# A change to a kernel

A Trainium2 kernel in raw Bass. Each change is traced through the code before it is run; then its result is given, and at the end why.

## The inputs

From the reference program:

~~~python
kernel_name = 'mk_flamingo_gated_d1_seqx_r2_65f1e9'
~~~

The reference program's inputs, by name, type and shape:

~~~text
x: float32 [8, 512, 512]
ctx_1024: float32 [8, 512, 512]
g_xattn: float32 [1]
g_ffn: float32 [1]
L0_xattn_w_igate: float32 [4, 1536]
L0_xattn_b_igate: float32 [4]
L0_xattn_w_fgate: float32 [4, 1536]
L0_xattn_b_fgate: float32 [4]
L0_xattn_ln_weight: float32 [512]
L0_ffn_Wg: float32 [8, 512]
L0_ffn_W1: float32 [8, 512, 2048]
L0_ffn_b1: float32 [8, 2048]
L0_ffn_W2: float32 [8, 2048, 512]
L0_ffn_b2: float32 [8, 512]
~~~

## The kernel

This version passes the check below. Parts that the changes do not touch are left out, as marked.

~~~python
from contextlib import ExitStack
import concourse.bass as bass
from concourse import mybir
F32 = mybir.dt.float32
F32R = mybir.dt.float32r
I32 = mybir.dt.int32
ALU = mybir.AluOpType
ACT = mybir.ActivationFunctionType
AX = mybir.AxisListType
P = 128
B, S, D = 8, 512, 512
NH = 4
DH = D // NH
ST = S // P
KT = D // P
E = 8
HID = 2048
HT = HID // P
TOK = B * S
# ... lines 20 to 27 left out
assert HI == CT * NC and CW <= 512 and CAP <= HI * RT
PAD = P
NQ = TOPK * TT
LN_EPS = 1e-5
# ... lines 32 to 38 stand in the diff
ROUND = 1.5 * 2 ** 23
START = 3
class Chain:
    def __init__(self, engine, signal, turn=0, per_turn=0):
        self.engine, self.sem, self.turn, self.per_turn, self.n = engine, signal, turn, per_turn, 0
# ... lines 44 to 46 left out
        self.engine.wait_ge(self.sem, self.turn * self.per_turn + self.n)
    def closed(self):
        assert self.n == self.per_turn, (self.sem, self.n)
def build(nc, x, ctx_in, g_xattn, g_ffn, w_ig, b_ig, w_fg, b_fg, ln_w, w_router, w1, b1, w2, b2, out):
# ... lines 51 to 57 stand in the diff
    with stack:
        def sb(name, shape, dt=F32, where=stack):
            return where.enter_context(nc.sbuf_tensor(name, shape, dt))
        def sem(name):
            return stack.enter_context(nc.semaphore(name))
        PS = stack.enter_context(nc.psum_tensor("PS", [P, 8, 512], F32))
        ident = sb("ident", [P, P])
# ... lines 65 to 67 left out
        a_mem = ExitStack()
        ones = sb("ones", [P, S], F32, a_mem)
# ... lines 70 to 79 left out
        base = sb("base", [P, NQ, E], F32, a_mem)
        rb = sb("rb", [P, 8, NQ], F32, a_mem)
        row_f = sb("row_f", [P, E * HI], F32, a_mem)
        b_mem = a_mem.enter_context(ExitStack())
        one_lo = sb("one_lo", [P, 2, QG, P], F32, b_mem)
        one_hi = sb("one_hi", [P, 2, QG, E * HI], F32, b_mem)
# ... lines 86 to 105 stand in the diff
        heads = [sb(f"heads{p}", [P, ST, NH, VW], F32, a_mem) for p in range(2)]
        x_back = sb("x_back", [P, ST, D], F32, a_mem)
        xn = sb("xn", [P, ST, D], F32, a_mem)
        xnT = sb("xnT", [P, KT, S], F32, a_mem)
        x_front = sb("x_front", [P, ST, D], F32, a_mem)
        qn = sb("qn", [P, ST, D], F32, a_mem)
        vs = [sb(f"vs{p}", [P, ST, NH, VW], F32, a_mem) for p in range(2)]
        setup_mem = a_mem.enter_context(ExitStack())
        wload = sb("wload", [GR, 3 * D], F32, setup_mem)
        rload = sb("rload", [E, D], F32, setup_mem)
        bload = sb("bload", [E * HT, P], F32, setup_mem)
        setup_mem.close()
# ... lines 118 to 124 stand in the diff
        h_raw = sb("h_raw", [P, 3, CW])
        h_hi = sb("h_hi", [P, 3, CW], F32R)
        h_lo = sb("h_lo", [P, 3, CW], F32R)
# ... lines 128 to 137 left out
        const_in = sem("const_in")
# ... lines 139 to 142 left out
        v_setup = sem("v_setup")
# ... lines 144 to 148 left out
        q_made = sem("q_made")
        front_turned = sem("front_turned")
        front_copied = sem("front_copied")
# ... lines 152 to 166 stand in the diff
        scores_made = sem("scores_made")
        scored = sem("scored")
        head_summed = sem("head_summed")
# ... lines 170 to 212 left out
        weight_copied = sem("weight_copied")
        V, A, G, T = nc.vector, nc.scalar, nc.gpsimd, nc.tensor
        N_CONST = 9
# ... lines 216 to 222 stand in the diff
        SCORE_ORDER = [0, 1, 3, 2]
        MADE = [1, 3, 3, 4]
        READ = [-3, -1, -1, 0]
        NEEDED = [1, 2, 4, 4]
        score_ps = [PS[:, SCORE, 0:S], PS[:, SCORE + 1, 0:S - P], PS[:, SCORE + 2, 0:S - 2 * P],
                    PS[:, SCORE + 1, S - P:S]]
        def near(b, step):
            return (b[0], b[1] + step)
        def at(b, each, more):
            return b[0] * (2 * each) + (b[1] * each + more)
        def at_own(b, each, more):
            return b[0] * each + (b[1] // 2 * each + more)
        def number(b):
            return b[0] * 2 + b[1]
        EARLY, MIDDLE = range(0, HT // 2), range(HT // 2, HT - 4)
        LATE = range(HT - 4, HT)
        LAST_BATCH = (0, B - 1)
        def one_hot(out, width, which):
            return nc.vector.tensor_tensor(out, iota_p[:, 0:width].rearrange("p (o c) -> p o c", o=1).to_broadcast([P, QG, width]),
                                           which.rearrange("p (q o) -> p q o", o=1).to_broadcast([P, QG, width]), ALU.is_equal)
        def times_value(ops, g, a):
            value = rb[:, 6 + a, g * QG:(g + 1) * QG].rearrange("p (q o) -> p q o", o=1).to_broadcast([P, QG, E * HI])
            return ops.tensor_tensor(hi_vals[:, g % 2, :, a, :], one_hi[:, g % 2, :, :], value, ALU.mult)
        def residual(engine, ops, b):
# ... lines 247 to 249 left out
            for t in range(ST):
                ins = ops.tensor_tensor(xn[:, t, :].rearrange("p (h c) -> p h c", h=NH), heads[b[1] % 2][:, t, :, 0:DH],
                                        gvec[:, :].rearrange("p (h c) -> p h c", h=NH), ALU.mult)
# ... lines 253 to 255 left out
            for t in range(ST):
                ins = ops.tensor_tensor(x_back[:, t, :], x_back[:, t, :], xn[:, t, :], ALU.add)
            ins.then_inc(x1_made, 1)
        def there(b):
            return not isinstance(b[0], int) or 0 <= b[1] < B
# ... lines 261 to 271 left out
        def wait_past(eng, signal, value):
            if not isinstance(value, int) or value > 0:
                eng.wait_ge(signal, value)
        def wait_apart(eng, signal, value):
            if isinstance(value, int):
                return wait_past(eng, signal, value)
            eng.wait_ge(signal, value)
            eng.sem_inc(passed, 1)
# ... lines 280 to 287 left out
        def raw_w1(j):
            return raw[:, (j // 2) % 2, 0:2 * D].rearrange("p (k c) -> p k c", k=KT)[:, :, (j % 2) * P:(j % 2 + 1) * P]
# ... lines 290 to 293 left out
        def _(sp):
            def load_front(b):
                wait_apart(sp, q_made, at(b, 4, 0))
                sp.dma_start(x_front[:, :, :], x_rows[number(b)]).then_inc(x_front_in, 16)
            def load_ctx(b):
                p = b[1] % 2
                wait_apart(sp, head_summed, at(b, 4, -4))
                for t in range(ST):
                    sp.dma_start(vs[p][:, t, :, 0:DH], ctx_rows[number(b), t]).then_inc(ctx_in_sb[p], 16)
# ... lines 303 to 316 stand in the diff
            def store_xn(b):
                wait_apart(sp, xn_made, at(b, 1, 1))
                sp.dma_start(xn_rows[number(b)], xn[:, :, :]).then_inc(xn_stored, 16)
            def slot(b):
                ahead, front, back = near(b, 2), near(b, 1), near(b, -1)
                if there(front):
                    load_ctx(front)
                if there(ahead):
                    load_front(ahead)
                if there(back):
# ... lines 327 to 341 stand in the diff
            sp.dma_start(tanh_f[:, :], g_ffn.partition_broadcast(P)).then_inc(const_in, 16)
            sp.dma_start(gvec[:, :], ln_w.partition_broadcast(P)).then_inc(const_in, 16)
            sp.dma_start(xn_dram[TOK:TOK + PAD, :], zeros[:, :]).then_inc(xn_stored, 16)
            sp.dma_start(out[TOK:TOK + PAD, :], zeros[:, :]).then_inc(x1_stored, 16)
            for b in range(-1, 2):
                slot((0, b))
            with sp.Fori(0, (B - 4) // 2) as i:
                slot((i, 2))
                slot((i, 3))
            for b in range(B - 2, B):
                slot((0, b))
            def load_weights(e, g, wait):
                if wait is not None:
                    wait_apart(sp, w_ready, wait)
                sp.dma_start(raw[:, g % 2, 0:2 * D].rearrange("p (k c) -> p k c", k=KT),
                             w1[e].rearrange("(k p) n -> p k n", p=P)[:, :, 2 * g * P:(2 * g + 2) * P]).then_inc(raw_in[g % 2], 16)
                sp.dma_start(raw[:, g % 2, 2 * D:4 * D].rearrange("p (j n) -> p j n", j=2),
# ... lines 359 to 365 left out
            def load_b2(e):
                wait_apart(sp, y_taken, START + e * HI)
                sp.dma_start(b2_row[:, :], b2[e].partition_broadcast(P)).then_inc(b2_in, 16)
            with sp.Fori(0, E - 1) as e:
# ... lines 370 to 373 left out
            sp.wait_ge(y_added, 16 * HI * E)
            sp.wait_ge(x1_stored, 16 * (B + 1))
            sp.wait_ge(xn_stored, 16 * (B + 1))
            sp.wait_ge(const_in, 16 * N_CONST)
        @block.gpsimd
# ... lines 379 to 385 stand in the diff
            G.affine_select(out=ident[:, :], in_=ones[:, 0:P], compare_op=ALU.is_equal, fill=0.0, base=0,
                            pattern=[[-1, P]], channel_multiplier=1).then_inc(pool_const, 1)
            for p in range(2):
# ... lines 389 to 395 stand in the diff
                   allow_small_or_imprecise_dtypes=True)
            G.iota(token[:, :].rearrange("p (k t) -> p k t", k=TOPK), pattern=[[0, TOPK], [P, TT]], base=-TOK,
                   channel_multiplier=1, allow_small_or_imprecise_dtypes=True)
            G.iota(pad_row[:, :], pattern=[[0, 1]], base=TOK, channel_multiplier=1,
                   allow_small_or_imprecise_dtypes=True).then_inc(pool_const, 1)
            def mask(b, h):
                wait_apart(pool, decay_made, at(b, 4, h + 1))
                diag = decay[h % 2][:, :, :].rearrange("p t s -> p (t s)")
                diag = bass.AP(diag.tensor, diag.offset, [list(diag.ap[0]), [S + P, ST], [1, P]])
                G.affine_select(out=diag, in_=diag, compare_op=ALU.is_ge, fill=0.0, base=0,
                                pattern=[[0, ST], [1, P]], channel_multiplier=-1).then_inc(decay_masked, 1)
            def slot(b):
# ... lines 408 to 410 left out
                if there(near(b, -1)):
                    residual(pool, G, near(b, -1))
# ... lines 413 to 417 left out
            with pool.Fori(0, (B - 4) // 2) as i:
                slot((i, 2))
                slot((i, 3))
            for b in range(B - 2, B):
                slot((0, b))
            def first_rests(tiles):
                for j in tiles:
                    pool.wait_ge(w_upper, j + 1)
                    G.tensor_tensor(w_lo[:, w_at(j), 0:D].rearrange("p (k c) -> p k c", k=KT), raw_w1(j),
                                    w_hi[:, w_at(j), 0:D].bitcast(F32).rearrange("p (k c) -> p k c", k=KT), ALU.subtract)
                    G.tensor_tensor(w_lo[:, w_at(j), D:2 * D], raw_w2(j), w_hi[:, w_at(j), D:2 * D].bitcast(F32), ALU.subtract)\
# ... lines 429 to 431 left out
            for g in range(NQ // QG):
                pool.wait_ge(one_hi_made, g + 1)
                times_value(G, g, 0).then_inc(rows_spread, 1)
            pool.wait_ge(table_made, 2)
            pool.wait_ge(xn_stored, 16 * (B + 1))
            pool.wait_ge(x1_stored, 16 * (B + 1))
            pool.wait_ge(const_in, 16 * N_CONST)
            def gather(rows, ring, free):
                if free is not None:
                    wait_apart(pool, rows_turned, free)
                G.indirect_dma_start(out=gathered[0:RT, ring, :], out_offset=None, in_=xn_dram[:, :],
                                     in_offset=bass.IndirectOffsetOnAxis(ap=rows[0:RT, :], axis=0)
                                     ).then_inc(row_in[ring], 16)
            def add_rows(e, u, ordered=True):
# ... lines 446 to 448 left out
                G.indirect_dma_start(out=out[:, :], out_offset=bass.IndirectOffsetOnAxis(ap=rows_add[u % CT][0:RT, :], axis=0),
                                     in_=y_out[0:RT, u % CT, :], in_offset=None, compute_op=ALU.add,
# ... lines 451 to 454 left out
            def expert(e, last):
# ... lines 456 to 458 left out
                G.tensor_copy(rows_turn[:, 0:turns], slot_row[:, bass.ds(e * HI + CT, turns)]).then_inc(turn_rows_copied, 1)
# ... lines 460 to 467 left out
                pool.sem_inc(rows_free, 1)
# ... lines 469 to 472 left out
        def _(pe):
            pe.wait_ge(const_in, 16 * N_CONST)
            pe.wait_ge(pool_const, 4)
            for k in range(3 * KT):
                T.transpose(PS[:, 0, k * GR:(k + 1) * GR], wload[:, k * P:(k + 1) * P], ident[0:GR, 0:GR])
            for k in range(KT):
                T.transpose(PS[:, 1, k * E:(k + 1) * E], rload[:, k * P:(k + 1) * P], ident[0:E, 0:E])
            T.transpose(PS[:, 2, 0:P], bload[:, :], ident[:, :]).then_inc(weights_turned, 1)
            pe.wait_ge(consts_ready, 1)
            def turn_front(b, pos):
# ... lines 483 to 485 left out
                elif t == 0:
                    pe.wait_ge(ctx_in_sb[p], at_own(b, 64, 64))
# ... lines 488 to 490 left out
                for k in range(KT):
                    rows = qn[:, t, k * P:(k + 1) * P] if pos < ST else vs[p][:, t, k, 0:DH]
                    ins = T.transpose(PS[:, TURN + pos % 2, k * P:(k + 1) * P], rows, ident[:, :])
                ins.then_inc(front_turned, 1)
# ... lines 495 to 513 stand in the diff
                    wait_past(pe, scored, at(b, 16, 4 * h + READ[place]))
                    T.matmul(score_ps[t], kT[p][:, h, t * P:(t + 1) * P], qT[p][:, h, t * P:S],
                             start=True, stop=True).then_inc(scores_made, 1)
            def outputs(b, h):
                p = b[1] % 2
                wait_past(pe, head_copied, at(b, 4, h))
                for s in range(ST):
                    pe.wait_ge(scored, at(b, 16, 4 * h + NEEDED[s]))
                    for t in range(s + 1):
                        ins = T.matmul(head_ps[:, s, 0:DH + 1], decay[h % 2][:, t, s * P:(s + 1) * P],
                                       vs[p][:, t, h, 0:DH + 1], start=(t == 0), stop=(t == s))
                ins.then_inc(head_summed, 1)
            def columns_before(b, more):
                return min(b[1] + more, B) if isinstance(b[0], int) else at(b, 1, more)
# ... lines 528 to 534 stand in the diff
                    ins = T.transpose(back_ps(t, spread)[:, k * P:(k + 1) * P], xn[:, t, k * P:(k + 1) * P], ident[:, :])
                ins.then_inc(back_turned, 1)
            def router_products(b):
                pe.wait_ge(back_copied, START + at(b, 4, 4))
                pe.wait_ge(front_copied, min(b[1] + 4, B) * 8 if isinstance(b[0], int) else at(b, 8, 32))
                pe.wait_ge(logits_copied, START + at(b, 1, 0))
                for k in range(KT):
                    ins = T.matmul(PS[0:E, TURN + 1, :], wrouter[:, k, :], xnT[:, k, :], start=(k == 0), stop=(k == KT - 1))
                ins.then_inc(router_summed, 1)
            def turn_logits(b):
                wait_apart(pe, router_copied, at(b, 1, 1))
                for t in range(ST):
                    ins = T.transpose(logit_ps[:, t, :], logit_rows[:, t * P:(t + 1) * P], ident[0:E, 0:E])
                ins.then_inc(logits_made, 1)
            def slot(b):
                front, last = near(b, 1), near(b, -2)
                def turns(kind, *positions):
                    for t in positions:
                        if kind == "q" and there(front):
                            turn_front(front, t)
                        if kind == "ctx" and there(front):
                            turn_front(front, ST + t)
                        if kind == "x1" and there(last):
# ... lines 558 to 571 left out
                    outputs(b, 0)
                turns("ctx", 0, 1, 2, 3)
                if there(front):
# ... lines 575 to 581 stand in the diff
                    scores(b, 3)
                    outputs(b, 2)
# ... lines 584 to 590 stand in the diff
                    scores(front, 0)
            for b in range(-2, 2):
                slot((0, b))
            with pe.Fori(0, (B - 4) // 2) as i:
                slot((i, 2))
                slot((i, 3))
            for b in range(B - 2, B + 2):
# ... lines 598 to 600 left out
            T.matmul(PS[:, 0, :], upper[:, :], flat, start=True, stop=True)
            T.matmul(PS[:, 1, :], ones[:, 0:P], flat, start=True, stop=True).then_inc(ranks_made, 1)
            for q in range(NQ):
# ... lines 604 to 606 left out
                T.matmul(PS[:, 2, 0:2 * E * HI], one_lo[:, q // QG % 2, q % QG, :], hi_vals[:, q // QG % 2, q % QG, :, :].rearrange("p a h -> p (a h)"),
                         start=(q == 0), stop=(q == NQ - 1)).then_inc(onehot_used, 1)
            def turn_rows(t, bank, landed, copied):
# ... lines 610 to 612 left out
                for k in range(KT):
                    ins = T.transpose(PS[:, XB + bank, k * P:k * P + RT], gathered[0:RT, t, k * P:(k + 1) * P], ident[0:RT, 0:RT])
# ... lines 615 to 618 left out
            def first_layer(e, n):
# ... lines 620 to 626 left out
                for k in range(KT):
                    for a, (w, v) in enumerate(((w_hi, x_hi), (w_hi, x_lo), (w_lo, x_hi))):
                        ins = T.matmul(PS[:, HB + n % 3, 0:CW], w[:, w_at(j), k * P:(k + 1) * P], v[:, c, k, :],
                                       start=(k == 0 and a == 0), stop=(k == KT - 1 and a == 2))
                ins.then_inc(h_summed, 1)
            def expert(e, last):
                def second_layer(n):
                    c, j = divmod(n, HT)
                    pe.wait_ge(h_split, e * STEPS + (n + 1))
                    for t in range(CT):
                        if j == 0:
                            pe.wait_ge(y_taken, START + e * HI + (CT * (c - 1) + t + 1))
                        for a, (h, w) in enumerate(((h_hi, w_hi), (h_hi, w_lo), (h_lo, w_hi))):
                            ins = T.matmul(PS[0:RT, YB + t, :], h[:, n % 3, t * RT:(t + 1) * RT], w[:, w_at(j), D:2 * D],
# ... lines 641 to 657 left out
        def _(act):
            def seed(kind, b, chain):
                n = (ST, ST * NH, ST)[kind]
                act.wait_ge(var_made[kind], at(b, 1, 1))
                chain(A.activation(small[kind][:, 3, 0:n], small[kind][:, 2, 0:n], ACT.Ln))
                A.activation(small[kind][:, 3, 0:n], small[kind][:, 3, 0:n], ACT.Exp, scale=-0.5).then_inc(seed_made[kind], 1)
            def copy_front(b, pos):
                dst = (qT, kT)[pos // ST][b[1] % 2][:, :, (pos % ST) * P:(pos % ST + 1) * P]
                act.wait_ge(front_turned, at(b, 8, pos + 1))
                if pos == 0:
                    wait_past(act, head_summed, at(b, 4, -4))
                A.copy(dst, PS[:, TURN + pos % 2, :].rearrange("p (k c) -> p k c", k=KT)).then_inc(front_copied, 1)
            def softplus(b, chain):
# ... lines 671 to 689 stand in the diff
                A.copy(heads[b[1] % 2][:, :, h, 0:DH + 1], head_ps[:, :, 0:DH + 1]).then_inc(head_copied, 1)
            def copy_back(b, t, spread):
                act.wait_ge(back_turned, START + at(b, 4, t + 1))
                if t == 0:
                    act.wait_ge(logits_made, START + at(b, 1, 0))
                A.copy(xnT[:, :, t * P:(t + 1) * P], back_ps(t, spread).rearrange("p (k c) -> p k c", k=KT)).then_inc(back_copied, 1)
            def copy_router(b):
                act.wait_ge(router_summed, at(b, 1, 1))
                act.wait_ge(logits_made, START + at(b, 1, 0))
                A.copy(logit_rows[:, :], PS[0:E, TURN + 1, :]).then_inc(router_copied, 1)
            def slot(b, chain):
                ahead, front, back, last = near(b, 2), near(b, 1), near(b, -1), near(b, -2)
                def copies(kind, *positions):
                    for t in positions:
                        if kind == "q" and there(front):
                            copy_front(front, t)
                        if kind == "ctx" and there(front):
                            copy_front(front, ST + t)
                        if kind == "x1" and there(last):
# ... lines 709 to 718 left out
                copies("x1", 2, 3)
                if there(b):
                    copy_head(b, 0)
# ... lines 722 to 728 stand in the diff
                    softplus(front, chain)
                if there(b):
                    copy_head(b, 1)
# ... lines 732 to 739 left out
                if there(front):
                    exponentials(front, 0)
            fixed = Chain(act, a_setup)
            A.preload_act_table_set("natural_log_exp_and_others")
            slot((0, -2), fixed)
            act.wait_ge(const_in, 16 * N_CONST)
            A.activation(tanh_x[:, :], tanh_x[:, :], ACT.Tanh)
            A.activation(tanh_f[:, :], tanh_f[:, :], ACT.Tanh).then_inc(tanh_made, 1)
            A.preload_act_table_set("natural_log_exp_and_others")
            for b in range(-1, 2):
                slot((0, b), fixed)
            with act.Fori(0, (B - 4) // 2) as i:
# ... lines 752 to 755 left out
            for b in range(B - 2, B):
                slot((0, b), fixed)
            def upper_x(c, t, bank, turned):
                act.wait_ge(rows_turned, turned)
                A.copy(x_hi[:, c, :, t * RT:(t + 1) * RT],
                       PS[:, XB + bank, :].rearrange("p (k c) -> p k c", k=KT)[:, :, 0:RT]).then_inc(x_upper, 1)
            def upper_w(j, raw_arrived, free=None):
# ... lines 763 to 767 left out
                A.copy(w_hi[:, w_at(j), 0:D].rearrange("p (k c) -> p k c", k=KT), raw_w1(j))
                A.copy(w_hi[:, w_at(j), D:2 * D], raw_w2(j)).then_inc(w_upper, 1)
# ... lines 770 to 772 left out
            act.wait_ge(head_summed, NH * B)
# ... lines 774 to 784 left out
            A.activation(prob[:, :, :], prob[:, :, :], ACT.Exp).then_inc(b_exp, 1)
            first_w(EARLY[6:])
            act.wait_ge(x1_stored, 16 * (B + 1))
            act.wait_ge(xn_stored, 16 * (B + 1))
            act.wait_ge(logits_copied, START + B)
# ... lines 790 to 794 left out
            def hidden(e, n):
                if n % STEPS == 0:
                    if n > 0:
                        act.wait_ge(h_upper, e * STEPS + n)
                    A.copy(b1_now[:, :], b1_all[:, bass.ds(e * HT + n // STEPS * HT, HT)]).then_inc(b1_copied, 1)
# ... lines 800 to 803 left out
                A.activation(h_raw[:, n % 3, :], PS[:, HB + n % 3, 0:CW], ACT.Gelu, bias=b1_now[:, n % HT:n % HT + 1])
                A.activation(h_hi[:, n % 3, :], PS[:, HB + n % 3, 0:CW], ACT.Gelu,
                             bias=b1_now[:, n % HT:n % HT + 1]).then_inc(h_upper, 1)
# ... lines 807 to 819 left out
            with act.Fori(0, E - 1) as e:
                expert(e, False)
            expert(E - 1, True)
# ... lines 823 to 829 stand in the diff
                chain(V.tensor_tensor(w, y, v, ALU.mult))
                chain(V.tensor_tensor(w, w, y, ALU.mult))
                chain(V.tensor_scalar(w, w, -0.5, 1.5, ALU.mult, ALU.add))
                chain(V.tensor_tensor(y, y, w, ALU.mult))
            def row_stats(kind, src, chain):
                for t in range(ST):
                    ins = V.bn_stats(stats[kind][:, t, :], src[:, t, :])
                chain(ins)
                dve.sem_inc(passed, 1)
                mv = small[kind][:, 0:2, 0:ST].rearrange("p a t -> p t a")
                for t in range(ST):
                    ins = V.bn_aggr(mv[:, t, :], stats[kind][:, t, :])
                chain(ins)
                V.tensor_scalar(small[kind][:, 2, 0:ST], small[kind][:, 1, 0:ST], LN_EPS, None, ALU.add).then_inc(var_made[kind], 1)
            def normalise(kind, t, dst, src):
                return V.tensor_scalar(dst[:, t, :], src[:, t, :], small[kind][:, 0, t:t + 1], small[kind][:, 3, t:t + 1],
                                       ALU.subtract, ALU.mult)
# ... lines 847 to 849 left out
            def front_norm(b, chain):
                newton(0, b, ST, chain)
                wait_past(dve, front_turned, at(b, 8, -4))
                for t in range(ST):
# ... lines 854 to 881 stand in the diff
                    dve.wait_ge(scores_made, at(b, 16, 4 * h + MADE[place]))
                    d = decay[h % 2][:, t, t * P:S]
                    V.scalar_tensor_tensor(d, score_ps[t], SCORE_SCALE, d, ALU.mult, ALU.mult).then_inc(scored, 1)
            NHT = ST * NH
            def head_plane(k):
                return small[1][:, k, :]
            def back_stats(b, chain):
                hs, st = heads[b[1] % 2], stats[1]
                dve.wait_ge(head_copied, at(b, 4, 4))
                for t in range(ST):
                    for h in range(NH):
                        ins = V.bn_stats(st[:, t * NH + h, :], hs[:, t, h, 0:DH])
                chain(ins)
                dve.wait_ge(expneg_made, at(b, 1, 1))
                sums = hs[:, :, :, DH]
                r = head_plane(5).rearrange("p (t h) -> p t h", t=ST)
                V.scalar_tensor_tensor(r, sums, -1.0, sums, ALU.mult, ALU.max)
                V.tensor_tensor(head_plane(6), st[:, :, 1], st[:, :, 4], ALU.add)
                V.tensor_tensor(head_plane(7), st[:, :, 1], st[:, :, 4], ALU.subtract)
                chain(V.tensor_tensor(head_plane(8), st[:, :, 2], st[:, :, 5], ALU.add))
                V.tensor_tensor(r, r, expneg[b[1] % 2][:, :, :], ALU.max)
                V.tensor_scalar(head_plane(6), head_plane(6), 0.5, None, ALU.mult)
                chain(V.scalar_tensor_tensor(head_plane(7), head_plane(7), 0.25, head_plane(7), ALU.mult, ALU.mult))
                V.tensor_scalar(head_plane(5), head_plane(5), NORM_EPS, None, ALU.add)
                chain(V.scalar_tensor_tensor(head_plane(7), head_plane(8), 1.0 / DH, head_plane(7), ALU.mult, ALU.add))
                chain(V.reciprocal(head_plane(5), head_plane(5)))
                chain(V.tensor_tensor(head_plane(7), head_plane(7), head_plane(5), ALU.mult))
                chain(V.tensor_tensor(head_plane(7), head_plane(7), head_plane(5), ALU.mult))
                V.tensor_scalar(head_plane(2), head_plane(7), LN_EPS, None, ALU.add).then_inc(var_made[1], 1)
            def back_norm(b, chain):
                hs = heads[b[1] % 2]
                newton(1, b, NHT, chain)
                chain(V.tensor_tensor(head_plane(9), head_plane(3), head_plane(5), ALU.mult))
                for t in range(ST):
                    for h in range(NH):
                        k = t * NH + h
                        ins = V.tensor_scalar(hs[:, t, h, 0:DH], hs[:, t, h, 0:DH], small[1][:, 6, k:k + 1], small[1][:, 9, k:k + 1],
                                              ALU.subtract, ALU.mult)
# ... lines 920 to 932 left out
            def slot(b, chain):
                ahead, front, back, last = near(b, 2), near(b, 1), near(b, -1), near(b, -2)
# ... lines 935 to 938 left out
                if there(back):
                    back_norm(back, chain)
                if there(b):
# ... lines 942 to 960 stand in the diff
                    copy_logits(last)
            slot((0, -2), link)
            dve.wait_ge(weights_turned, 1)
            wt = PS[:, 0, 0:3 * KT * GR].rearrange("p (k g) -> p k g", g=GR)
            link(V.tensor_copy(wgate[:, :, :], wt[:, 0:2 * KT, :]))
            link(V.tensor_tensor(wgate[:, KT:2 * KT, :], wgate[:, KT:2 * KT, :], wt[:, 2 * KT:3 * KT, :], ALU.add))
            link(V.tensor_copy(wrouter[:, :, :], PS[:, 1, 0:KT * E].rearrange("p (k e) -> p k e", e=E)))
            link(V.tensor_copy(b1_all[:, :], PS[:, 2, 0:P]))
            dve.wait_ge(tanh_made, 1)
            link(V.tensor_scalar(gvec[:, :], gvec[:, :], 1.0, tanh_x[:, 0:1], ALU.add, ALU.mult))
            dve.sem_inc(consts_ready, 1)
# ... lines 972 to 974 left out
            with dve.Fori(0, (B - 4) // 2) as i:
                chain = Chain(dve, v_chain, i, 2 * V_SLOT)
# ... lines 977 to 979 left out
            for b in range(B - 2, B):
# ... lines 981 to 990 left out
            dve.wait_ge(logits_copied, START + B)
            def over_e(v, n):
                return v.rearrange("p (q o) -> p q o", o=1).to_broadcast([P, n, E])
            link(V.tensor_reduce(rb[:, 1, 0:TT], logits[:, :, :], AX.X, ALU.max))
            V.tensor_tensor(prob[:, :, :], logits[:, :, :], over_e(rb[:, 1, 0:TT], TT), ALU.subtract).then_inc(b_sub, 1)
            dve.wait_ge(b_exp, 1)
            link(V.tensor_reduce(rb[:, 1, 0:TT], prob[:, :, :], AX.X, ALU.add))
            link(V.reciprocal(rb[:, 1, 0:TT], rb[:, 1, 0:TT]))
            link(V.tensor_tensor(prob[:, :, :], prob[:, :, :], over_e(rb[:, 1, 0:TT], TT), ALU.mult))
            for k in range(TOPK):
# ... lines 1001 to 1004 left out
                link(V.tensor_tensor(work[:, q0:q1, :], work[:, q0:q1, :], first, ALU.mult))
                link(V.tensor_reduce(rb[:, 2, q0:q1], work[:, q0:q1, :], AX.X, ALU.max))
                link(V.tensor_tensor(chosen[:, q0:q1, :], first, over_e(rb[:, 2, q0:q1], TT), ALU.is_equal))
                if k == 0:
                    link(V.scalar_tensor_tensor(prob[:, :, :], chosen[:, q0:q1, :], -2.0, prob[:, :, :], ALU.mult, ALU.add))
            dve.sem_inc(choice_made, 1)
            dve.wait_ge(ranks_made, 1)
            link(V.tensor_copy(work[:, :, :], PS[:, 1, :].rearrange("p (q e) -> p q e", e=E)))
            for ex in range(E):
                ins = V.tensor_tensor_scan(base[:, :, ex], ones[:, 0:NQ], work[:, :, ex], 0.0, ALU.mult, ALU.add)
            link(ins)
            link(V.tensor_tensor(base[:, :, :], base[:, :, :], work[:, :, :], ALU.subtract))
            link(V.tensor_tensor(base[:, :, :], base[:, :, :], PS[:, 0, :].rearrange("p (q e) -> p q e", e=E), ALU.add))
            link(V.tensor_tensor(base[:, :, :], base[:, :, :], chosen[:, :, :], ALU.mult))
            link(V.tensor_reduce(rb[:, 3, :], base[:, :, :], AX.X, ALU.add))
            link(V.tensor_scalar(rb[:, 4, :], rb[:, 3, :], 1.0 / RT, 0.5 / RT - 0.5, ALU.mult, ALU.add))
            link(V.tensor_scalar(rb[:, 4, :], rb[:, 4, :], ROUND, None, ALU.add))
            link(V.tensor_scalar(rb[:, 4, :], rb[:, 4, :], -ROUND, None, ALU.add))
            link(V.scalar_tensor_tensor(rb[:, 5, :], rb[:, 4, :], -float(RT), rb[:, 3, :], ALU.mult, ALU.add))
            link(V.tensor_scalar(rb[:, 2, :], rb[:, 2, :], -float(HI), float(E * HI), ALU.mult, ALU.add))
            link(V.tensor_tensor(rb[:, 4, :], rb[:, 4, :], rb[:, 2, :], ALU.add))
            link(V.tensor_scalar(rb[:, 3, :], rb[:, 3, :], float(CAP), DROPPED, ALU.is_ge, ALU.mult))
            link(V.tensor_tensor(rb[:, 4, :], rb[:, 4, :], rb[:, 3, :], ALU.add))
            V.tensor_tensor(rb[:, 6, :], token[:, :], rb[:, 5, :], ALU.subtract)
            link(V.tensor_scalar(rb[:, 7, :], top, tanh_f[:, 0:1], None, ALU.mult))
# ... lines 1030 to 1039 left out
            V.tensor_copy(slot_weight[:, :], PS[:, 2, E * HI:2 * E * HI]).then_inc(table_made, 1)
# ... lines 1041 to 1047 left out
            def rest_of_x(c, t, bank, count):
                dve.wait_ge(x_upper, count)
                V.tensor_tensor(x_lo[:, c, :, t * RT:(t + 1) * RT], PS[:, XB + bank, :].rearrange("p (k c) -> p k c", k=KT)[:, :, 0:RT],
                                x_hi[:, c, :, t * RT:(t + 1) * RT].bitcast(F32), ALU.subtract).then_inc(x_ready, 1)
            dve.wait_ge(x1_stored, 16 * (B + 1))
            dve.wait_ge(xn_stored, 16 * (B + 1))
# ... lines 1054 to 1059 left out
            def expert(e, last):
# ... lines 1061 to 1063 left out
                def take(c):
                    for t in range(CT):
# ... lines 1066 to 1073 left out
                        V.tensor_tensor(y_out[0:RT, t, :], PS[0:RT, YB + t, :], b2_row[0:RT, :], ALU.add).then_inc(y_taken, 1)
                def weigh_rows(c):
                    for t in range(CT):
# ... lines 1077 to 1079 left out
                        V.tensor_scalar(y_out[0:RT, t, :], y_out[0:RT, t, :], weight_now[0:RT, u:u + 1], None,
                                        ALU.mult).then_inc(y_ready, 1)
# ... lines 1082 to 1120 left out
~~~

## The check

Each version is built for the chip and then run in the instruction-level simulator with its race detector on. The run must end, and the outputs must be finite and agree with the reference within bounds. A version can fail by a data race, a semaphore race, a deadlock, NaN or inf, wrong values, a read of memory that it has not written, or a refusal by the build. The simulator fills memory that was never written with NaN and refuses most reads of bytes that still belong to an earlier tile.

## Change 1, to the kernel above

~~~diff
--- before.py
+++ after.py
@@ -32,7 +32,7 @@
 NORM_EPS = 1e-6
 SCORE_SCALE = float(DH) ** -0.5
 VW = DH + 2
-GR = 36
+GR = 2 * NH
 DROPPED = 1000.0
 LOWEST = -3.0e38
 QG = 8
@@ -51,7 +51,7 @@
     x_rows = x.rearrange("b (t p) d -> b p t d", p=P)
     ctx_rows = ctx_in.rearrange("b (t p) (h c) -> b t p h c", p=P, h=NH)
     xn_dram = nc.dram_tensor("xn_rows", (TOK + PAD, D), F32, kind="Internal").ap()
-    negmax_dram = nc.dram_tensor("negmax_rows", (B, NH * S), F32, kind="Internal").ap()
+    maxima_dram = nc.dram_tensor("maxima_rows", (B, NH * S), F32, kind="Internal").ap()
     out_rows = out[0:TOK, :].rearrange("(b t p) d -> b p t d", b=B, p=P)
     xn_rows = xn_dram[0:TOK, :].rearrange("(b t p) d -> b p t d", b=B, p=P)
     stack = ExitStack()
@@ -86,20 +86,20 @@
         hi_vals = sb("hi_vals", [P, 2, QG, 2, E * HI], F32, b_mem)
         b_mem.close()
         zeros = sb("zeros", [P, D], F32, a_mem)
-        gate_bias = sb("gate_bias", [GR, 1], F32, a_mem)
+        gate_bias = sb("gate_bias", [P, GR], F32, a_mem)
+        not_after = sb("not_after", [P, P], F32, a_mem)
         tanh_x = sb("tanh_x", [P, 1], F32, a_mem)
         wrouter = sb("wrouter", [P, KT, E], F32, a_mem)
         wgate = sb("wgate", [P, 2 * KT, GR], F32, a_mem)
         gvec = sb("gvec", [P, D], F32, a_mem)
-        g_f = sb("g_f", [NH, S], F32, a_mem)
-        g_i = sb("g_i", [NH, S], F32, a_mem)
-        g_t = sb("g_t", [NH, S], F32, a_mem)
-        g_cum = sb("g_cum", [NH, S], F32, a_mem)
+        g_pre = sb("g_pre", [P, ST, GR], F32, a_mem)
+        g_t = sb("g_t", [P, ST, NH], F32, a_mem)
+        g_log = sb("g_log", [P, ST, NH], F32, a_mem)
+        g_cum = sb("g_cum", [P, ST, NH], F32, a_mem)
         g_max = sb("g_max", [NH, S], F32, a_mem)
-        g_rows = sb("g_rows", [GR, S], F32, a_mem)
-        g_neg = sb("g_neg", [NH, S], F32, a_mem)
         logit_rows = sb("logit_rows", [E, S], F32, a_mem)
-        cols = [sb(f"cols{p}", [P, ST, GR], F32, a_mem) for p in range(2)]
+        cols = [sb(f"cols{p}", [P, ST, NH], F32, a_mem) for p in range(2)]
+        top_log = [sb(f"top_log{p}", [P, ST, NH], F32, a_mem) for p in range(2)]
         expneg = [sb(f"expneg{p}", [P, ST, NH], F32, a_mem) for p in range(2)]
         stats = [sb(f"stats{k}", [P, (ST, ST * NH, ST)[k], 6], F32, a_mem) for k in range(3)]
         small = [sb(f"small{k}", [P, 10, ST * NH], F32, a_mem) for k in range(3)]
@@ -118,7 +118,7 @@
         qT = [sb(f"qT{p}", [P, KT, S], F32, a_mem) for p in range(2)]
         kT = [sb(f"kT{p}", [P, KT, S], F32, a_mem) for p in range(2)]
         decay = [sb(f"decay{p}", [P, ST, S], F32, a_mem) for p in range(2)]
-        negmax = [sb(f"negmax{p}", [P, NH, S], F32, a_mem) for p in range(2)]
+        maxima = [sb(f"maxima{p}", [P, NH, S], F32, a_mem) for p in range(2)]
         a_mem.close()
         x_hi = sb("x_hi", [P, NC, KT, CW], F32R)
         x_lo = sb("x_lo", [P, NC, KT, CW], F32R)
@@ -152,15 +152,17 @@
         back_turned = sem("back_turned")
         back_copied = sem("back_copied")
         gates_made = sem("gates_made")
-        gates_taken = sem("gates_taken")
         abs_made = sem("abs_made")
         softplus_made = sem("softplus_made")
-        negrow_made = sem("negrow_made")
-        negrow_out = sem("negrow_out")
-        negmax_in = [sem(f"negmax_in{p}") for p in range(2)]
-        gate_rows_made = sem("gate_rows_made")
+        logs_made = sem("logs_made")
+        sums_made = sem("sums_made")
+        rows_made = sem("rows_made")
+        max_made = sem("max_made")
+        max_out = sem("max_out")
+        max_turned = sem("max_turned")
+        top_made = sem("top_made")
+        maxima_in = [sem(f"maxima_in{p}") for p in range(2)]
         cols_made = sem("cols_made")
-        cols_copied = sem("cols_copied")
         expneg_made = sem("expneg_made")
         decay_made = sem("decay_made")
         decay_masked = sem("decay_masked")
@@ -216,7 +218,9 @@
         TURN, GATE, SCORE, HEAD = 0, 2, 3, 6
         places = PS[:, HEAD:HEAD + 2, :].rearrange("p b (s c) -> p (b s) c", s=2)
         head_ps = places[:, :, 0:VW]
-        cols_ps = PS[:, GATE, 0:ST * GR].rearrange("p (t g) -> p t g", t=ST)
+        gates_ps = PS[:, GATE, 0:ST * GR].rearrange("p (t g) -> p t g", t=ST)
+        sums_ps = PS[:, GATE, 32:32 + ST * NH].rearrange("p (t h) -> p t h", t=ST)
+        max_ps = PS[:, GATE, 64:64 + ST * NH].rearrange("p (t h) -> p t h", t=ST)
         logit_ps = PS[:, TURN + 1, 0:ST * E].rearrange("p (t e) -> p t e", t=ST)
         def back_ps(t, spread):
             return PS[:, (GATE, SCORE, SCORE + 1, SCORE + 2)[t] if spread else GATE, :]
@@ -303,14 +307,14 @@
             def load_back(b):
                 wait_apart(sp, x1_stored, at(b, 16, 16))
                 sp.dma_start(x_back[:, :, :], x_rows[number(b)]).then_inc(x_back_in, 16)
-            def spread_negmax(b):
+            def spread_maxima(b):
                 p = b[1] % 2
-                wait_apart(sp, negrow_made, at(b, 1, 1))
-                sp.dma_start(negmax_dram[number(b)].rearrange("(h s) -> h s", h=NH), g_neg[:, :]).then_inc(negrow_out, 16)
-                wait_apart(sp, negrow_out, at(b, 16, 16))
+                wait_apart(sp, max_made, at(b, 1, 1))
+                sp.dma_start(maxima_dram[number(b)].rearrange("(h s) -> h s", h=NH), g_max[:, :]).then_inc(max_out, 16)
+                wait_apart(sp, max_out, at(b, 16, 16))
                 wait_apart(sp, decay_made, at(b, 4, -4))
-                sp.dma_start(negmax[p][:, :, :].rearrange("q h s -> q (h s)"),
-                             negmax_dram[number(b)].partition_broadcast(P)).then_inc(negmax_in[p], 16)
+                sp.dma_start(maxima[p][:, :, :].rearrange("q h s -> q (h s)"),
+                             maxima_dram[number(b)].partition_broadcast(P)).then_inc(maxima_in[p], 16)
             def store_x1(b):
                 wait_apart(sp, x1_made, START + at(b, 1, 1))
                 sp.dma_start(out_rows[number(b)], x_back[:, :, :]).then_inc(x1_stored, 16)
@@ -327,15 +331,15 @@
                     load_back(back)
                     store_x1(back)
                 if there(front):
-                    spread_negmax(front)
+                    spread_maxima(front)
                 if there(back):
                     store_xn(back)
             slot((0, -2))
             sp.wait_ge(pool_const, 1)
             sp.dma_start(wload[0:NH, :], w_fg).then_inc(const_in, 16)
-            sp.dma_start(wload[32:32 + NH, :], w_ig).then_inc(const_in, 16)
-            sp.dma_start(gate_bias[0:NH, :], b_fg.rearrange("(h o) -> h o", o=1)).then_inc(const_in, 16)
-            sp.dma_start(gate_bias[32:32 + NH, :], b_ig.rearrange("(h o) -> h o", o=1)).then_inc(const_in, 16)
+            sp.dma_start(wload[NH:GR, :], w_ig).then_inc(const_in, 16)
+            sp.dma_start(gate_bias[:, 0:NH], b_fg.partition_broadcast(P)).then_inc(const_in, 16)
+            sp.dma_start(gate_bias[:, NH:GR], b_ig.partition_broadcast(P)).then_inc(const_in, 16)
             sp.dma_start(rload[:, :], w_router).then_inc(const_in, 16)
             sp.dma_start(bload[:, :], b1.rearrange("e (j p) -> (e j) p", p=P)).then_inc(const_in, 16)
             sp.dma_start(tanh_x[:, :], g_xattn.partition_broadcast(P)).then_inc(const_in, 16)
@@ -379,7 +383,6 @@
         def _(pool):
             for s in from_start:
                 pool.sem_inc(s, START)
-            G.memset(wload[:, :], 0.0)
             G.memset(zeros[:, :], 0.0).then_inc(pool_const, 1)
             G.memset(ones[:, :], 1.0).then_inc(pool_const, 1)
             pool.wait_ge(pool_const, 2)
@@ -389,7 +392,8 @@
                 G.memset(vs[p][:, :, :, DH:VW], 1.0)
             G.affine_select(out=upper[:, :], in_=ones[:, 0:P], compare_op=ALU.is_gt, fill=0.0, base=0,
                             pattern=[[1, P]], channel_multiplier=-1)
-            G.memset(g_rows[:, :], 0.0)
+            G.affine_select(out=not_after[:, :], in_=ones[:, 0:P], compare_op=ALU.is_ge, fill=0.0, base=0,
+                            pattern=[[1, P]], channel_multiplier=-1)
             G.iota(iota_e[:, :, :], pattern=[[0, NQ], [-1, E]], base=E, channel_multiplier=0,
                    allow_small_or_imprecise_dtypes=True)
             G.iota(iota_p[:, :], pattern=[[1, P]], base=0, channel_multiplier=0,
@@ -495,19 +499,31 @@
             def gate_products(b):
                 p = b[1] % 2
                 pe.wait_ge(front_copied, at(b, 8, 8))
-                wait_past(pe, gates_taken, at(b, 1, 0))
+                wait_past(pe, top_made, at(b, 1, 0))
                 if b[1] >= 2:
                     pe.wait_ge(back_copied, START + at(b, 4, -8))
-                for k in range(2 * KT):
-                    src = qT[p][:, k, :] if k < KT else kT[p][:, k - KT, :]
-                    ins = T.matmul(PS[0:GR, GATE, :], wgate[:, k, :], src, start=(k == 0), stop=(k == 2 * KT - 1))
+                for t in range(ST):
+                    for k in range(2 * KT):
+                        src = (qT[p] if k < KT else kT[p])[:, k % KT, t * P:(t + 1) * P]
+                        ins = T.matmul(gates_ps[:, t, :], src, wgate[:, k, :], start=(k == 0), stop=(k == 2 * KT - 1))
                 ins.then_inc(gates_made, 1)
-            def gate_columns(b):
-                wait_apart(pe, gate_rows_made, at(b, 1, 1))
-                wait_apart(pe, cols_copied, at(b, 1, 0))
+            def gate_sums(b):
+                pe.wait_ge(logs_made, at(b, 1, 1))
+                T.matmul(sums_ps, not_after[:, :], g_log[:, :, :], start=True, stop=False)
+                for t in range(ST - 1):
+                    earlier = g_log[:, t:t + 1, :].to_broadcast([P, ST - 1 - t, NH])
+                    ins = T.matmul(sums_ps[:, t + 1:ST, :], ones[:, 0:P], earlier, start=False, stop=(t == ST - 2))
+                ins.then_inc(sums_made, 1)
+            def turn_gates(b):
+                pe.wait_ge(cols_made, at(b, 1, 1))
                 for t in range(ST):
-                    ins = T.transpose(cols_ps[:, t, :], g_rows[:, t * P:(t + 1) * P], ident[0:GR, 0:GR])
-                ins.then_inc(cols_made, 1)
+                    ins = T.transpose(PS[0:NH, GATE, t * P:(t + 1) * P], cols[b[1] % 2][:, t, :], ident[:, :])
+                ins.then_inc(rows_made, 1)
+            def turn_maxima(b):
+                wait_apart(pe, max_made, at(b, 1, 1))
+                for t in range(ST):
+                    ins = T.transpose(max_ps[:, t, :], g_max[:, t * P:(t + 1) * P], ident[0:NH, 0:NH])
+                ins.then_inc(max_turned, 1)
             def scores(b, h):
                 p = b[1] % 2
                 for place, t in enumerate(SCORE_ORDER):
@@ -528,7 +544,7 @@
             def turn_back(b, t, spread):
                 pe.wait_ge(xn_made, at(b, 1, 1))
                 if t == 0:
-                    pe.wait_ge(cols_copied, columns_before(b, 3))
+                    pe.wait_ge(top_made, columns_before(b, 3))
                 if t == 0 or not spread:
                     pe.wait_ge(back_copied, START + at(b, 4, t))
                 for k in range(KT):
@@ -575,7 +591,12 @@
                     gate_products(front)
                 if there(b):
                     scores(b, 2)
+                if there(front):
+                    gate_sums(front)
+                if there(b):
                     outputs(b, 1)
+                if there(front):
+                    turn_gates(front)
                 if there(last) and there(b):
                     router_products(last)
                 if there(b):
@@ -584,7 +605,7 @@
                 if there(last) and there(b):
                     turn_logits(last)
                 if there(front):
-                    gate_columns(front)
+                    turn_maxima(front)
                 if there(b):
                     outputs(b, 3)
                 if there(front):
@@ -671,19 +692,19 @@
                 act.wait_ge(abs_made, at(b, 1, 1))
                 chain(A.activation(g_t[:, :], g_t[:, :], ACT.Exp, scale=-1.0))
                 A.activation(g_t[:, :], g_t[:, :], ACT.Ln, bias=1.0).then_inc(softplus_made, 1)
-            def exp_negmax(b):
-                act.wait_ge(cols_copied, at(b, 1, 1))
+            def exp_top(b):
+                act.wait_ge(top_made, at(b, 1, 1))
                 wait_past(act, x1_made, START + at(b, 1, -1))
-                A.activation(expneg[b[1] % 2][:, :, :], cols[b[1] % 2][:, :, 32:32 + NH], ACT.Exp).then_inc(expneg_made, 1)
+                A.activation(expneg[b[1] % 2][:, :, :], top_log[b[1] % 2][:, :, :], ACT.Exp, scale=-1.0).then_inc(expneg_made, 1)
             def exponentials(b, h):
                 p = b[1] % 2
                 if h == 0:
-                    act.wait_ge(cols_copied, at(b, 1, 1))
-                    act.wait_ge(negmax_in[p], at_own(b, 16, 16))
+                    act.wait_ge(cols_made, at(b, 1, 1))
+                    act.wait_ge(maxima_in[p], at_own(b, 16, 16))
                 wait_past(act, head_summed, at(b, 4, h - 1))
                 for t in range(ST):
-                    ins = A.activation(decay[h % 2][:, t, t * P:S], negmax[p][:, h, t * P:S], ACT.Exp,
-                                       bias=cols[p][:, t, h:h + 1])
+                    ins = A.activation(decay[h % 2][:, t, t * P:S], maxima[p][:, h, t * P:S], ACT.Exp,
+                                       bias=cols[p][:, t, h:h + 1], scale=-1.0)
                 ins.then_inc(decay_made, 1)
             def copy_head(b, h):
                 act.wait_ge(head_summed, at(b, 4, h + 1))
@@ -722,7 +743,7 @@
                 copies("ctx", 0, 1, 2, 3)
                 if there(b):
                     exponentials(b, 2)
-                    exp_negmax(b)
+                    exp_top(b)
                 if there(ahead):
                     seed(0, ahead, chain)
                 if there(front):
@@ -823,7 +844,7 @@
         @block.vector
         def _(dve):
             link = Chain(dve, v_setup)
-            V_SLOT = 29
+            V_SLOT = 26
             def newton(kind, b, n, chain):
                 v, y, w = (small[kind][:, k, 0:n] for k in (2, 3, 4))
                 dve.wait_ge(seed_made[kind], at(b, 1, 1))
@@ -854,28 +875,27 @@
                     normalise(0, t, qn, x_front).then_inc(q_made, 1)
             def gates_first(b, chain):
                 dve.wait_ge(gates_made, at(b, 1, 1))
-                gates = PS[:, GATE, :]
-                V.tensor_scalar(g_f[:, :], gates[0:NH, :], gate_bias[0:NH, 0:1], None, ALU.add)
-                chain(V.tensor_scalar(g_i[:, :], gates[32:32 + NH, :], gate_bias[32:32 + NH, 0:1], None, ALU.add))
-                dve.sem_inc(gates_taken, 1)
-                V.scalar_tensor_tensor(g_t[:, :], g_f[:, :], -1.0, g_f[:, :], ALU.mult, ALU.max).then_inc(abs_made, 1)
-            def gates_second(b, chain):
+                bias = gate_bias[:, :].rearrange("p (o g) -> p o g", o=1).to_broadcast([P, ST, GR])
+                chain(V.tensor_tensor(g_pre[:, :, :], gates_ps, bias, ALU.add))
+                f = g_pre[:, :, 0:NH]
+                V.scalar_tensor_tensor(g_t[:, :, :], f, -1.0, f, ALU.mult, ALU.max).then_inc(abs_made, 1)
+            def gate_logs(b):
                 dve.wait_ge(softplus_made, at(b, 1, 1))
-                chain(V.scalar_tensor_tensor(g_f[:, :], g_f[:, :], 0.0, g_t[:, :], ALU.min, ALU.subtract))
-                chain(V.tensor_tensor_scan(g_cum[:, :], ones[0:NH, :], g_f[:, :], 0.0, ALU.mult, ALU.add))
-                chain(V.tensor_tensor(g_i[:, :], g_i[:, :], g_cum[:, :], ALU.subtract))
-                chain(V.tensor_tensor_scan(g_max[:, :], ones[0:NH, :], g_i[:, :], LOWEST, ALU.mult, ALU.max))
-                wait_past(dve, negrow_out, at(b, 16, 0))
-                wait_past(dve, cols_made, at(b, 1, 0))
-                V.tensor_scalar(g_neg[:, :], g_max[:, :], -1.0, None, ALU.mult).then_inc(negrow_made, 1)
-                V.tensor_copy(g_rows[0:NH, :], g_i[:, :])
-                V.scalar_tensor_tensor(g_rows[32:32 + NH, :], g_cum[:, :], -1.0, g_max[:, :], ALU.mult, ALU.subtract)\
-                    .then_inc(gate_rows_made, 1)
-            def gate_columns(b):
-                dve.wait_ge(cols_made, at(b, 1, 1))
+                V.scalar_tensor_tensor(g_log[:, :, :], g_pre[:, :, 0:NH], 0.0, g_t[:, :, :], ALU.min, ALU.subtract)\
+                    .then_inc(logs_made, 1)
+            def gate_columns(b, chain):
+                dve.wait_ge(sums_made, at(b, 1, 1))
                 wait_past(dve, decay_made, at(b, 4, -4))
+                V.tensor_tensor(cols[b[1] % 2][:, :, :], g_pre[:, :, NH:GR], sums_ps, ALU.subtract).then_inc(cols_made, 1)
+                chain(V.tensor_copy(g_cum[:, :, :], sums_ps))
+            def gate_maxima(b):
+                dve.wait_ge(rows_made, at(b, 1, 1))
+                wait_past(dve, max_out, at(b, 16, 0))
+                V.tensor_tensor_scan(g_max[:, :], ones[0:NH, :], PS[0:NH, GATE, :], LOWEST, ALU.mult, ALU.max).then_inc(max_made, 1)
+            def gate_tops(b):
+                dve.wait_ge(max_turned, at(b, 1, 1))
                 wait_past(dve, expneg_made, at(b, 1, -1))
-                V.tensor_copy(cols[b[1] % 2][:, :, :], cols_ps).then_inc(cols_copied, 1)
+                V.tensor_tensor(top_log[b[1] % 2][:, :, :], g_cum[:, :, :], max_ps, ALU.add).then_inc(top_made, 1)
             def weigh(b, h):
                 dve.wait_ge(decay_masked, at(b, 4, h + 1))
                 for place, t in enumerate(SCORE_ORDER):
@@ -942,19 +962,24 @@
                     weigh(b, 1)
                 if there(ahead):
                     front_stats(ahead, chain)
+                if there(front):
+                    gates_first(front, chain)
+                if there(ahead):
                     front_norm(ahead, chain)
                 if there(front):
-                    gates_first(front, chain)
+                    gate_logs(front)
                 if there(b):
                     weigh(b, 2)
                 if there(front):
-                    gates_second(front, chain)
+                    gate_columns(front, chain)
                 if there(back):
                     second_stats(back, chain)
+                if there(front):
+                    gate_maxima(front)
                 if there(b):
                     weigh(b, 3)
                 if there(front):
-                    gate_columns(front)
+                    gate_tops(front)
                 if there(back):
                     second_norm(back, chain)
                 if there(last):
~~~

### Trace

1. The diff in order, without judgement.
 - `GR` goes from 36 to `2 * NH` = 8; the DRAM scratch is renamed.
 - `gate_bias` becomes [P, 8] and `not_after` is added. The `g_*` tiles become [P, ST, ..], except `g_max` [4, 512]. `cols` is [P, ST, 4], and `top_log` is new.
 - `negmax` is renamed `maxima`. The semaphores are replaced by `logs_made`, `sums_made`, `rows_made`, `max_made`, `max_out`, `max_turned`, `top_made` and `maxima_in`.
 - In bank GATE (2), `gates_ps` takes columns 0..31, `sums_ps` 32..47 and `max_ps` 64..79.
 - SP: `spread_maxima` and the constant loads. Pool: two memsets go and one `affine_select` comes.
 - PE: `gate_products` by t, `gate_sums`, `turn_gates`, `turn_maxima`, and a `turn_back` wait on `top_made`.
 - ACT: `exp_top`, and `scale=-1.0` in `exponentials`.
 - DVE: `V_SLOT` 29 to 26, five gate functions and a new slot order.

2. Constants. Are `wload` and `gate_bias` fully written without the memset? `wload[0:NH]` and `wload[NH:GR]` cover all 8 partitions. The two broadcasts cover columns 0..3 and 4..7 on 128 partitions. The loads are two for `wload`, two for `gate_bias`, then rload, bload, tanh_x, tanh_f and gvec, which is 9 = `N_CONST`. The increments of `pool_const` are zeros, ones, ident and pad_row, four in all, and neither removed memset carried one. `not_after` is issued before the pad_row iota. Each Q7 core takes its instructions in order, so the fourth increment also covers `not_after`, and `pe.wait_ge(pool_const, 4)` closes this.

3. The chain count. Removed links: one in the old `gates_first` and four in `gates_second`, five in all. Added: one in `gates_first` and one in `gate_columns`. 29 - 5 + 2 = 26, equal to `V_SLOT`. The count agrees.

4. Accumulation in bank GATE. Does `start=True` for t = 1 harm group t = 0? The Trainium skill's PSUM page says that the first matmul's flag clears written bits over the bank and leaves data. Group 0 has finished its eight matmuls by then, so its values stay. In `gate_sums` the first matmul writes all 16 columns and sets their bits. The later ones add to tiles t+1..3 (12, 8, 4 columns). Tile s thus holds its own prefix plus the totals of tiles 0..s-1, which is the cumulative sum. The moving operand repeats `g_log` with step 0, a read only. Finding: the arithmetic is right.

5. Gate reads. `gates_first` has one PSUM input and one SBUF input, a legal pair for VectorE. PE reaches `gate_sums` only after `logs_made`, which follows `softplus_made`, `abs_made` and the chained read of `gates_ps`. That read and the sums write are ordered.

6. `gate_columns` against `turn_gates`. The DVE lines are:
 `V.tensor_tensor(cols[...], g_pre[:, :, NH:GR], sums_ps, ALU.subtract).then_inc(cols_made, 1)`
 `chain(V.tensor_copy(g_cum[:, :, :], sums_ps))`
 The PE lines are `pe.wait_ge(cols_made, at(b, 1, 1))`, then a transpose into `PS[0:NH, GATE, t * P:(t + 1) * P]`. Does the PE write overlap bytes the copy still reads? For t = 0 it covers columns 0..127 on partitions 0..3. `sums_ps` is columns 32..47 on partitions 0..127, so the overlap is partitions 0..3, columns 32..47, in bank 2.

7. Is there an order between those two? First trip, slot (0, -1), front = (0, 0): the subtract completes and `cols_made` becomes 1. PE waits for 1 and may start the transpose at once. The copy stands after the increment in DVE order. Its own completion is signalled through `chain` (`v_chain` or `v_setup`), which no printed PE line in this stretch waits on. Between `gate_sums(front)` and `turn_gates(front)` PE runs only `outputs(b, 1)`, absent here because b = -1. When present it waits on `scored` from weighing issued before `gate_columns`. A middle trip, b = 2 with front 3, has `cols_made` >= 4 and the same gap. The last, front = 7, has `cols_made` >= 8 and again nothing covers the copy.

8. Could `rows_made` or a later wait repair it? `gate_maxima` waits for `rows_made`, which is DVE waiting on PE, the wrong direction. Finding: the DVE read of `sums_ps` and the PE write have no ordering path. The two engines also use one bank and quadrant together, which the PSUM page gives as a collision even at disjoint columns. A late copy would take transposed values into `g_cum` on partitions 0..3.

9. The remaining places. `turn_maxima` waits for `max_made`, after the scan has read the row, so its writes to columns 64..79 are ordered. `g_max` is rewritten only after `max_out` at 16 per batch, and after PE has passed the earlier transposes on the way to `rows_made`. `g_log` is rewritten after PE's next `gate_products`, which PE issues after `gate_sums`; the intervening `top_made` wait implies the sums are finished. `top_log` alternates by parity with an `expneg_made` wait.

10. Bank reuse. `gate_products` waits on `top_made` for the previous batch, so the read of `max_ps` is over. `turn_back` of slot-2 waits `top_made` to slot+1, so the batches through `slot` have finished with the bank. Both close.

11. Deadlock. DVE runs `gate_logs` before `weigh(b, 2)`, and PE needs it before `outputs(b, 1)`. `softplus` on ACT stands after `exponentials(b, 2)`, which needs only the sum of head 0 from `outputs(b, 0)`. PE has issued that earlier. `gate_columns` follows `weigh(b, 2)`, whose scores PE issues before `gate_sums`. `scores(b, 3)` comes after `turn_gates`, while DVE runs `gate_maxima` before `weigh(b, 3)`. No cycle appears. The values agree as well: exp(col - max), and exp(-(cum + max)) for the floor.

12. Weighing. The only fault found is the unordered pair of step 7. It is present on every batch from the first and does not depend on timing for a detector that follows the waits. No build refusal or earlier unwritten read showed up. The forecast is a data race on bank GATE between the `g_cum` copy and the first transpose of `turn_gates`.

Verdict before the run: it fails with a data race (chance of passing: 4 in 100).

### Result

The version failed with a data race.

~~~text
PsumBankConflict: PSUM bank conflict (core 0): PE WRITE(PS) and the earlier DVE READ(PS) both use PSUM bank 2, partitions 0-31, and nothing orders them: the earlier instruction is DVE instruction #44 and engine PE is only synchronized with DVE instructions through #43.
Prior Instruction I-6456 : DVE TensorCopy out=[dt.float32@g_cum_set:[[16, 128], [1, 16]]] in=[dt.float32@PS_set+1056:[[4096, 128], [1, 16]]]  update:S[v_setup]++1
Current Instruction I-1061 :  PE Matmult wait:S[cols_made]>=1 out=[dt.float32@PS_set+1024:[[4096, 4], [1, 128]]] in=[dt.float32@ident_set:[[128, 128], [1, 128]], dt.float32@cols0_set:[[16, 128], [1, 4]]] start_tensor_calc=True stop_tensor_calc=True is_transpose=True tile_size=(128, 32) tile_position=(0, 0) 
~~~

## Trying a fix

Step 7 found this: DVE #44 is the TensorCopy of sums_ps into g_cum, signalled on v_setup, while the PE transpose into bank 2 waits only for cols_made >= 1, which reaches #43, the subtract. The copy has to complete before that increment.

~~~diff
--- before.py
+++ after.py
@@ -887,6 +887,6 @@
                 dve.wait_ge(sums_made, at(b, 1, 1))
                 wait_past(dve, decay_made, at(b, 4, -4))
+                chain(V.tensor_copy(g_cum[:, :, :], sums_ps))
                 V.tensor_tensor(cols[b[1] % 2][:, :, :], g_pre[:, :, NH:GR], sums_ps, ALU.subtract).then_inc(cols_made, 1)
-                chain(V.tensor_copy(g_cum[:, :, :], sums_ps))
             def gate_maxima(b):
                 dve.wait_ge(rows_made, at(b, 1, 1))
~~~

The chained copy finishes before the subtract starts, so cols_made now covers both reads of sums_ps before turn_gates writes bank 2. V_SLOT stays 26, since no link is added or removed, and g_cum is still complete before gate_tops. No wait is added across engines, so no cycle arises. The remaining risk is a fault later in the run, in left-out lines or in the loop, that the early stop hid. Chance of passing: 87 in 100.

The patched version passed the check.

The pass confirms that copying first closes the PE and DVE conflict and that no later fault stops the check. The patched version was not run on a chip. The patch cures the fault and keeps the whole change. The subtract, and with it PE's transposes and ACT's wait on `cols_made`, now stands behind the chained wait for the copy.

## Why change 1 failed

The deciding rule is one engine at a time per PSUM bank and quadrant. It is in the message and in the Trainium skill's PSUM page, which measures `PSUM_COLLISION` and wrong reads for TensorE write against VectorE read, so a chip would be harmed whenever the two overlap. This kernel on a chip: not run.

Before the change, `gates_taken` rose after the chained last read of the gates, and `cols_copied` was carried by the one read of `cols_ps`.

The trace in hindsight. The forecast was right, and steps 6 to 8 decided it. The recounts hold: 29 - 5 + 2 = 26 links, nine constant loads, 12, 8 and 4 columns added by the later sums, `cols_made` of 4 at front 3 and 8 at front 7. The patched version settles the doubts of steps 2, 3, 4, 9, 10 and 11 for the simulator, because it keeps those lines and the count of 26. No second fault was named.

To carry over. When one engine reads a PSUM bank in several instructions before another engine writes that bank in the same quadrant, check that some wait of the writer covers the completion of every one of those reads. The increment may be carried by the last read, or may come after a wait for it. An increment on an earlier read does not by itself order a later one.
